# Edge phase of the graph attention kernel: residual and bias sum moved from TensorE and ScalarE to VectorE, with the scatter lag raised from five groups to six

A Trainium2 kernel in raw Bass, reviewed for correctness before it was run.

## The reference

~~~python
import numpy as np
import jax
import jax.numpy as jnp
def _softmax(x, axis=-1):
    return jax.nn.softmax(x, axis=axis)
def _gelu(x):
    return jax.nn.gelu(x, approximate=True)
def _silu(x):
    return jax.nn.silu(x)
def _sigmoid(x):
    return jax.nn.sigmoid(x)
def _layernorm(x, axis=-1, eps=1e-05):
    m = jnp.mean(x, axis=axis, keepdims=True)
    v = jnp.var(x, axis=axis, keepdims=True)
    return (x - m) / jnp.sqrt(v + eps)
def _scatter_add(tgt, idx, src, axis=0):
    return tgt.at[idx].add(src)
def _segment_sum(src, seg, n):
    return jax.ops.segment_sum(src, seg, n)
kernel_name = 'mk_gnn_resnorm_d1_gnn_r64_a435ef'
def setup_inputs(seed: int=0):
    np.random.seed(seed)
    _w = jnp.asarray
    def _rec_inputs():
        import jax
        import jax.numpy as jnp
        _gk = jax.random.key(seed)
        x = -0.000202 + 1 * jax.random.normal(jax.random.fold_in(_gk, 1), (100000, 128), jnp.float32)
        src = jax.random.randint(jax.random.fold_in(_gk, 2), (50000,), 0, 100000, jnp.int32)
        dst = jnp.minimum((100000 * jax.random.uniform(jax.random.fold_in(_gk, 3), (50000,)) ** 2.0).astype(jnp.int32), 99999)
        _o = jnp.argsort(dst, stable=True)
        src = src[_o]
        dst = dst[_o]
        edge_attr_16 = 0.00028786 + 0.999816 * jax.random.normal(jax.random.fold_in(_gk, 11), (50000, 16), jnp.float32)
        node_type_3 = jax.random.randint(jax.random.fold_in(_gk, 13), (100000,), 0, 3, jnp.int32)
        return (x, src, dst, edge_attr_16, node_type_3)
    x, src, dst, edge_attr_16, node_type_3 = _rec_inputs()
    def _L0_gnn_setup():
        import jax, jax.numpy as jnp
        import numpy as np
        N, E, C, ED = (50000, 9375, 128, 16)
        def _gat_params(key, c_in, c_out, edim):
            ks = jax.random.split(key, 6)
            s = lambda *sh: 1.0 / np.sqrt(sh[0])
            return dict(W=jax.random.normal(ks[0], (c_in, c_out), jnp.float32) * s(c_in), a_src=jax.random.normal(ks[1], (c_out,), jnp.float32) * s(c_out), a_dst=jax.random.normal(ks[2], (c_out,), jnp.float32) * s(c_out), We=jax.random.normal(ks[3], (edim, c_out), jnp.float32) * s(edim), a_edge=jax.random.normal(ks[4], (c_out,), jnp.float32) * s(c_out), b=jnp.zeros((c_out,), jnp.float32))
        def gat_conv(x, edge_index, edge_attr, W, a_src, a_dst, We, a_edge, b):
            src, dst = (edge_index[0], edge_index[1])
            n = x.shape[0]
            xs = x @ W
            al_s = xs @ a_src
            al_d = xs @ a_dst
            al_e = edge_attr @ We @ a_edge
            a = al_s[src] + al_d[dst] + al_e
            a = jnp.where(a > 0, a, 0.2 * a)
            m = jax.ops.segment_max(a, dst, num_segments=n)
            e = jnp.exp(a - m[dst])
            s = jax.ops.segment_sum(e, dst, num_segments=n)
            w = e / (s[dst] + 1e-16)
            out = jax.ops.segment_sum(w[:, None] * xs[src], dst, num_segments=n)
            return out + x + b
        key = jax.random.key(seed)
        k = jax.random.split(key, 8)
        inp = {'h': jax.random.normal(k[0], (N, C), jnp.float32), 'edge_index': jax.random.randint(k[1], (2, E), 0, N, jnp.int64), 'edge_attr': jax.random.normal(k[2], (E, ED), jnp.float32), 'node_type': jax.random.randint(k[3], (N,), 0, 3, jnp.int64)}
        for name, kk in (('v', k[4]), ('r', k[5]), ('i', k[6])):
            p = _gat_params(kk, C, C, ED)
            inp['W' + name] = p['W']
            inp['as' + name] = p['a_src']
            inp['ad' + name] = p['a_dst']
            inp['We' + name] = p['We']
            inp['ae' + name] = p['a_edge']
            inp['b' + name] = p['b']
        return inp
    _L0_gnn_all = _L0_gnn_setup()
    _L0_gnn_in = {k: v for k, v in _L0_gnn_all.items() if k in ('Wv', 'asv', 'adv', 'Wev', 'aev', 'bv', 'Wr', 'asr', 'adr', 'Wer', 'aer', 'br', 'Wi', 'asi', 'adi', 'Wei', 'aei', 'bi')}
    del _L0_gnn_all
    return {'x': x, 'src': src, 'dst': dst, 'edge_attr_16': edge_attr_16, 'node_type_3': node_type_3, 'L0_gnn_Wv': _L0_gnn_in['Wv'], 'L0_gnn_asv': _L0_gnn_in['asv'], 'L0_gnn_adv': _L0_gnn_in['adv'], 'L0_gnn_Wev': _L0_gnn_in['Wev'], 'L0_gnn_aev': _L0_gnn_in['aev'], 'L0_gnn_bv': _L0_gnn_in['bv'], 'L0_gnn_Wr': _L0_gnn_in['Wr'], 'L0_gnn_asr': _L0_gnn_in['asr'], 'L0_gnn_adr': _L0_gnn_in['adr'], 'L0_gnn_Wer': _L0_gnn_in['Wer'], 'L0_gnn_aer': _L0_gnn_in['aer'], 'L0_gnn_br': _L0_gnn_in['br'], 'L0_gnn_Wi': _L0_gnn_in['Wi'], 'L0_gnn_asi': _L0_gnn_in['asi'], 'L0_gnn_adi': _L0_gnn_in['adi'], 'L0_gnn_Wei': _L0_gnn_in['Wei'], 'L0_gnn_aei': _L0_gnn_in['aei'], 'L0_gnn_bi': _L0_gnn_in['bi']}
def reference(x, src, dst, edge_attr_16, node_type_3, L0_gnn_Wv, L0_gnn_asv, L0_gnn_adv, L0_gnn_Wev, L0_gnn_aev, L0_gnn_bv, L0_gnn_Wr, L0_gnn_asr, L0_gnn_adr, L0_gnn_Wer, L0_gnn_aer, L0_gnn_br, L0_gnn_Wi, L0_gnn_asi, L0_gnn_adi, L0_gnn_Wei, L0_gnn_aei, L0_gnn_bi):
    import jax
    import jax.numpy as jnp
    def _L0_gnn_ref(h, edge_index, edge_attr, node_type, Wv, asv, adv, Wev, aev, bv, Wr, asr, adr, Wer, aer, br, Wi, asi, adi, Wei, aei, bi):
        import jax, jax.numpy as jnp
        import numpy as np
        N, E, C, ED = (50000, 9375, 128, 16)
        def _gat_params(key, c_in, c_out, edim):
            ks = jax.random.split(key, 6)
            s = lambda *sh: 1.0 / np.sqrt(sh[0])
            return dict(W=jax.random.normal(ks[0], (c_in, c_out), jnp.float32) * s(c_in), a_src=jax.random.normal(ks[1], (c_out,), jnp.float32) * s(c_out), a_dst=jax.random.normal(ks[2], (c_out,), jnp.float32) * s(c_out), We=jax.random.normal(ks[3], (edim, c_out), jnp.float32) * s(edim), a_edge=jax.random.normal(ks[4], (c_out,), jnp.float32) * s(c_out), b=jnp.zeros((c_out,), jnp.float32))
        def gat_conv(x, edge_index, edge_attr, W, a_src, a_dst, We, a_edge, b):
            src, dst = (edge_index[0], edge_index[1])
            n = x.shape[0]
            xs = x @ W
            al_s = xs @ a_src
            al_d = xs @ a_dst
            al_e = edge_attr @ We @ a_edge
            a = al_s[src] + al_d[dst] + al_e
            a = jnp.where(a > 0, a, 0.2 * a)
            m = jax.ops.segment_max(a, dst, num_segments=n)
            e = jnp.exp(a - m[dst])
            s = jax.ops.segment_sum(e, dst, num_segments=n)
            w = e / (s[dst] + 1e-16)
            out = jax.ops.segment_sum(w[:, None] * xs[src], dst, num_segments=n)
            return out + x + b
        ov = gat_conv(h, edge_index, edge_attr, Wv, asv, adv, Wev, aev, bv)
        orr = gat_conv(h, edge_index, edge_attr, Wr, asr, adr, Wer, aer, br)
        oi = gat_conv(h, edge_index, edge_attr, Wi, asi, adi, Wei, aei, bi)
        is_var = (node_type == 0)[:, None]
        is_red = (node_type == 1)[:, None]
        out = jnp.where(is_var, ov, jnp.where(is_red, orr, oi))
        return jax.nn.relu(out)
    edge_index = jnp.stack([src, dst])
    x = _layernorm(x + _L0_gnn_ref(x, edge_index, edge_attr_16, node_type_3, L0_gnn_Wv, L0_gnn_asv, L0_gnn_adv, L0_gnn_Wev, L0_gnn_aev, L0_gnn_bv, L0_gnn_Wr, L0_gnn_asr, L0_gnn_adr, L0_gnn_Wer, L0_gnn_aer, L0_gnn_br, L0_gnn_Wi, L0_gnn_asi, L0_gnn_adi, L0_gnn_Wei, L0_gnn_aei, L0_gnn_bi), axis=-1)
    return x
_drawn_inputs = setup_inputs
def setup_inputs(seed=0):
    import zlib
    import numpy as np
    out = dict(_drawn_inputs(seed))
    spreads = {'L0_gnn_bv': (0.0, 0.313), 'L0_gnn_br': (0.0, 0.287), 'L0_gnn_bi': (0.0, 0.319)}
    factors = {'L0_gnn_asv': 8.577,
     'L0_gnn_adv': 64.0,
     'L0_gnn_Wev': 3.282,
     'L0_gnn_aev': 3.499,
     'L0_gnn_asr': 2.887,
     'L0_gnn_adr': 42.893,
     'L0_gnn_aer': 2.959,
     'L0_gnn_asi': 9.255,
     'L0_gnn_adi': 64.0,
     'L0_gnn_Wei': 3.73,
     'L0_gnn_aei': 3.653}
    for name, (base, spread) in spreads.items():
        noise = np.random.default_rng([zlib.crc32(name.encode()), seed]).standard_normal(out[name].shape)
        drawn = base * np.exp(spread * noise) if base else spread * noise
        out[name] = jnp.asarray(drawn.astype(out[name].dtype))
    for name, factor in factors.items():
        out[name] = (out[name] * factor).astype(out[name].dtype)
    return out
~~~

## The kernel before

This version passed the check below.

Parts that the change does not touch are left out, as marked.

~~~python
import concourse.bass as bass
from concourse import mybir
from contextlib import ExitStack
def gat_kernel(nc, x, src, dst, edge_attr, node_type, convs, out):
    fp32 = mybir.dt.float32
    i32 = mybir.dt.int32
    bf16 = mybir.dt.bfloat16
    ALU = mybir.AluOpType
    ACT = mybir.ActivationFunctionType
    X_AXIS = mybir.AxisListType.X
    N, C = x.shape
    E, ED = edge_attr.shape
    P = 128
    T = 3
    BIG = 1.0e30
    EPS = 1e-5
    TINY = 1e-16
    BJ = 8
    BLOCK = P * BJ
    FULL_BLOCKS = N // BLOCK
    TAIL_P = (N - FULL_BLOCKS * BLOCK) // BJ
    BLOCKS = FULL_BLOCKS + 1
    assert FULL_BLOCKS * BLOCK + TAIL_P * BJ == N
    SLOTS = 4
    BLOCK_LOOPS = FULL_BLOCKS // SLOTS
    U = 7
    LANE_EDGES = -(-E // (P * U * SLOTS)) * U * SLOTS
    GROUPS = LANE_EDGES // U
    FULL_LANES = E // LANE_EDGES
    LAST_LANE = E - FULL_LANES * LANE_EDGES
    assert FULL_LANES == P - 1 and 1 < LAST_LANE < LANE_EDGES
    PAD_DST = 1 << 17
    SKIP = 1 << 18
    assert N < PAD_DST
    RING = 28
    DIRECT = SLOTS
    LATER = GROUPS - RING - DIRECT
    assert DIRECT == SLOTS and LATER == 6 * 4 and LATER % SLOTS == 0 and RING % SLOTS == 0
    ROW = C + T
    LAG = 5
    ATTR_CHUNK = LANE_EDGES // 4
    def back(count, n):
        return max(count - n, 0) if isinstance(count, int) else count - n
    node_rows = nc.dram_tensor("node_rows", (N, ROW), fp32).ap()
    acc_rows = nc.dram_tensor("acc_rows", (P * LANE_EDGES, C), fp32).ap()
    later_rows = nc.dram_tensor("later_rows", (P * LATER * U, C), fp32).ap()\
        .rearrange("(p n) c -> p n c", n=LATER * U)
    REP = 32
    def first_rows(t, n, p):
        return t[bass.ds(n, p * BJ), :].rearrange("(p j) c -> p j c", j=BJ)
    with ExitStack() as ctx:
        def sb(name, shape, dt=fp32):
            return ctx.enter_context(nc.sbuf_tensor(name, shape, dt))
        def pb(name, n=512, dt=fp32):
            return ctx.enter_context(nc.psum_tensor(name, [P, n], dt))
        def sem(name):
            return ctx.enter_context(nc.semaphore(name))
        ident = sb("ident", [P, P])
        ident_b = sb("ident_b", [P, P], bf16)
        ones = sb("ones", [P, P])
        W3 = sb("W3", [P, T, C])
        WT = sb("WT", [P, T, C])
        We3 = sb("We3", [ED, T, C])
        WeT = sb("WeT", [P, T, ED])
# ... lines 65 to 70 left out
        g_edge = sb("g_edge", [P, T, ED])
        bias_parts = sb("bias_parts", [T * REP, BJ * C], bf16)
        src_idx = sb("src_idx", [P, LANE_EDGES], i32)
        row_idx = sb("row_idx", [P, LANE_EDGES], i32)
# ... lines 75 to 81 left out
        xs_ring = sb("xs_ring", [P, RING, U * C])
        rows = sb("rows", [P, SLOTS, BJ, ROW])
        z = sb("z", [P, SLOTS, BJ, C])
        xT = sb("xT", [P, 2, BJ * C])
# ... lines 86 to 88 left out
        own_j = sb("own_j", [BJ * T, BJ])
        onehot_all = sb("onehot_all", [P, BLOCKS, BJ * T], bf16)
        onehot3 = sb("onehot3", [P, 2, 3, REP], bf16)
        onehotT = sb("onehotT", [T * REP, 2, P], bf16)
        xst = sb("xst", [P, 2, U, C])
        px = sb("px", [P, U, C])
# ... lines 95 to 112 left out
        cin = sb("cin", [P, 4])
        types = px[:, :, :].rearrange("p a c -> p (a c)")[:, 0:BLOCKS * BJ].bitcast(i32)\
            .rearrange("p (b j) -> p b j", j=BJ)
        dI = acc[:, 0, 0:4, :].rearrange("p a c -> p (a c)")[:, 0:LANE_EDGES].bitcast(i32)
# ... lines 117 to 209 left out
        PAR_LOADS = 5 * T
        BIAS_LOADS = T
        block = ctx.enter_context(nc.Block())
        @block.sync
        def _(sp):
            def value(v):
                return v if isinstance(v, int) else sp.snap(sp.to_reg(v))
            def load_block(b, i, k, p):
                n = value(b * BLOCK)
                if not isinstance(i, int) or i > 0:
                    stored, read = value(16 * i), value(2 * (b - SLOTS + 1))
                    sp.wait_ge(s_row_out[k], stored)
                    sp.wait_ge(s_bsel_used, read)
                sp.dma_start(rows[0:p, k, :, 0:C], first_rows(x, n, p)).then_inc(s_row_in[k], 16)
            def store_rows(b, k, p):
                n, done = value(b * BLOCK), value(b + 1)
                sp.wait_ge(s_row_oh, done)
                sp.dma_start(first_rows(node_rows, n, p), rows[0:p, k, :, :]).then_inc(s_row_out[k], 16)
            def store_out(b, k, p):
                n, done = value(b * BLOCK), value(b + 1)
                sp.wait_ge(s_norm, done)
                sp.dma_start(first_rows(out, n, p), z[0:p, k, :, :]).then_inc(s_out[k], 16)
            sp.wait_ge(s_pad, 1)
            flat = src[0:FULL_LANES * LANE_EDGES].rearrange("(p j) -> p j", j=LANE_EDGES)
# ... lines 234 to 320 left out
        def _(pool):
            pool.memset(src_idx[:, :], 0).then_inc(s_pad, 1)
            pool.memset(types[:, FULL_BLOCKS, :], 0).then_inc(s_pad, 1)
            pool.memset(ident[:, :], 0.0).then_inc(s_const, 1)
            pool.memset(own_j[:, :], 1.0).then_inc(s_const, 1)
            for v in (onehot3[:, :, :, :], bias_parts[:, :]):
# ... lines 327 to 340 left out
            CHUNK_STEPS = T * (1 + ED.bit_length() - 1)
            def load_attr(c):
# ... lines 343 to 347 left out
                pool.wait_ge(s_score, 1 + CHUNK_STEPS * c)
                pool.dma_start(attr_c[0:112], full[0:112, lo:hi, :]).then_inc(s_attr, 16)
                pool.dma_start(attr_c[112:FULL_LANES], full[112:FULL_LANES, lo:hi, :]).then_inc(s_attr, 16)
                n = min(hi, LAST_LANE) - lo
                if n > 0:
# ... lines 353 to 386 left out
            def scatter_out(g):
                pool.wait_ge(e_norm, g + 1)
                for u in range(U):
                    j = g * U + u
                    pool.indirect_dma_start(
                        out=out, out_offset=bass.IndirectOffsetOnAxis(ap=out_idx[:, j:j + 1], axis=0),
                        in_=z[:, g % SLOTS, u, :], in_offset=None,
                        bounds_check=N - 1, oob_is_err=False).then_inc(s_sc[g % SLOTS], 16)
            pool.wait_ge(s_src, 48)
            def store_later(c):
# ... lines 397 to 424 left out
            for k in range(SLOTS):
                pool.wait_ge(s_row_out[k], 16 * ((BLOCKS - 1 - k) // SLOTS + 1))
            pool.wait_ge(s_idx, 1)
            for g in range(GROUPS + LAG):
                if g < SLOTS:
                    pool.wait_ge(s_bsel_used, 2 * (BLOCKS - (BLOCKS - 1 - g) % SLOTS))
                if g < GROUPS:
                    gather_rows(g)
# ... lines 433 to 440 left out
                if g == LAG:
                    for k in range(SLOTS):
                        pool.wait_ge(s_out[k], 16 * ((BLOCKS - 1 - k) // SLOTS + 1))
                if g == GROUPS + LAG - 1:
                    pool.wait_ge(e_z, GROUPS)
# ... lines 446 to 451 left out
            for k in range(SLOTS):
                pool.wait_ge(s_sc[k], 16 * U * (GROUPS // SLOTS))
            pool.wait_ge(f_act, 5)
            pool.indirect_dma_start(
                out=out, out_offset=bass.IndirectOffsetOnAxis(ap=fix_idx[:, 0:1], axis=0),
                in_=z[:, 0, 0, :], in_offset=None, bounds_check=N - 1, oob_is_err=False).then_inc(f_out, 16)
            pool.wait_ge(f_out, 16)
        @block.tensor
        def _(pe):
            def transpose(o, i, n, eye=ident):
                return nc.tensor.transpose(o, i, eye[0:n, 0:n])
            pe.wait_ge(s_onehots, 1)
# ... lines 464 to 488 left out
            for b in range(SLOTS):
# ... lines 490 to 498 left out
                if b == 3:
                    pe.wait_ge(s_setC, 1)
                    for t in range(T):
                        nc.tensor.matmul(ps_a[:, t:t + 1], lhsT=WT[:, t, :], rhs=a_src[:, t:t + 1], start=True, stop=True)
                        nc.tensor.matmul(ps_a[:, T + t:T + t + 1], lhsT=WT[:, t, :], rhs=a_dst[:, t:t + 1],
                                         start=True, stop=True)
                        last = nc.tensor.matmul(ps_a[:, 64 + t * ED:64 + (t + 1) * ED], lhsT=a_edge_bc[:, t, :],
                                                rhs=WeT[:, t, :], start=True, stop=True)
                    last.then_inc(s_setT, 1)
            with pe.Fori(1, BLOCK_LOOPS) as i:
                for k in range(SLOTS):
                    node_step(SLOTS * i + k, i, k)
            def source_transposed(g, k):
                pe.wait_ge(s_staged, g + 1)
                for h, (lo, hi) in enumerate(((0, 4), (4, U))):
                    pe.wait_ge(e_accT, back(2 * g, 3 - h))
                    pe.wait_ge(e_xdT, back(2 * g, 1 - h))
                    for u in range(lo, hi):
                        last = transpose(ps_x[h][:, (u - lo) * P:(u - lo + 1) * P], xst[:, k % 2, u, :], P)
                    last.then_inc(e_xT_ps, 1)
            def source_scores(g, k):
                pe.wait_ge(e_xT, 2 * g + 2)
                pe.wait_ge(e_al_used, g)
                for u in range(U):
                    nc.tensor.matmul(ps_a[:, u * T:(u + 1) * T], lhsT=xT[:, k % 2, u * P:(u + 1) * P],
                                     rhs=V_src[:, :], start=u == 0, stop=False)
            pe.wait_ge(s_setC, 2)
            source_transposed(0, 0)
            source_scores(0, 0)
            for b in range(SLOTS * BLOCK_LOOPS, BLOCKS):
                node_step(b, b // SLOTS, b % SLOTS)
            pe.wait_ge(s_ohT, BLOCKS)
            pe.wait_ge(s_bsel_used, 2 * BLOCKS)
            def dst_transposed(g, i, k):
                pe.wait_ge(s_gr[k], 16 * U * (i + 1))
                for h, (lo, hi) in enumerate(((0, 4), (4, U))):
                    pe.wait_ge(e_xT, 2 * g + 1 + h)
                    for u in range(lo, hi):
                        last = transpose(ps_x[h][:, (u - lo) * P:(u - lo + 1) * P], rows[:, k, u, 0:C], P)
                    last.then_inc(e_xdT_ps, 1)
            def dst_scores(g):
                pe.wait_ge(e_xdT, 2 * g + 2)
                for u in range(U):
                    last = nc.tensor.matmul(ps_a[:, u * T:(u + 1) * T], lhsT=xdT[:, u * P:(u + 1) * P],
                                            rhs=V_dst[:, :], start=False, stop=u == U - 1)
                last.then_inc(e_al, 1)
            def types_transposed(g, k):
                pe.wait_ge(e_rep, g + 1)
                pe.wait_ge(e_ohT, g)
                transpose(ps_o[0:T * REP, 0:P], onehot3[:, k % 2, :, :].rearrange("p r n -> p (r n)"), P, ident_b)\
                    .then_inc(e_ohT_ps, 1)
            def sums_transposed(g, k):
                q = k % 2
                for h, (lo, hi) in enumerate(((0, 4), (4, U))):
                    pe.wait_ge(e_xdT, 2 * g + 3 + h if not isinstance(g, int) else min(2 * g + 3 + h, 2 * GROUPS))
                    pe.wait_ge(e_acc, U * g + hi)
                    for u in range(lo, hi):
                        last = transpose(ps_x[h][:, (u - lo) * P:(u - lo + 1) * P], acc[:, q, u, :], P)
                    last.then_inc(e_accT_ps, 1)
            def apply_w(g, k, tiles):
                q = k % 2
                for u in tiles:
                    pe.wait_ge(e_accT, 2 * g + (1 if u < 4 else 2))
                    if u >= 4:
                        pe.wait_ge(e_w_used, U * g + u - 3)
                    elif u < 2:
                        pe.wait_ge(e_w_used, back(U * g, 2 - u))
                    else:
                        pe.wait_ge(e_bsel_used, 2 * g + u - 1)
                    nc.tensor.matmul(banks[u % 4][:, 0:T * C], lhsT=accT[:, q, u * P:(u + 1) * P],
                                     rhs=W3[:, :, :].rearrange("p t c -> p (t c)"), start=True, stop=True)\
                        .then_inc(e_w, 1)
            def residuals(g, k):
                pe.wait_ge(e_ohT, g + 1)
                pe.wait_ge(e_w_used, U * g)
                for h, (lo, hi) in enumerate(((0, 4), (4, U))):
                    bank = ps_b[h][:, 0:(hi - lo) * C]
                    nc.tensor.matmul(bank, lhsT=onehotT[:, k % 2, :],
                                     rhs=bias_parts[:, lo * C:hi * C], start=True, stop=False)
                    nc.tensor.matmul(bank.rearrange("p (j c) -> p j c", c=C), lhsT=ident[:, :],
                                     rhs=rows[:, k, lo:hi, 0:C], start=False, stop=True).then_inc(e_bsel, 1)
            def edge_step(g, i, k):
                known = isinstance(g, int)
                if not known or g + 1 < GROUPS:
                    dst_scores(g + 1)
                if not known or g > 0:
                    apply_w(g - 1, (k + 3) % SLOTS, (4, 5, 6))
                if not known or g < GROUPS:
                    sums_transposed(g, k)
                    residuals(g, k)
                    apply_w(g, k, (0, 1))
                    if not known or g + 2 < GROUPS:
                        source_transposed(g + 2, (k + 2) % SLOTS)
                    apply_w(g, k, (2, 3))
                    if not known or g + 1 < GROUPS:
                        types_transposed(g + 1, (k + 1) % SLOTS)
                    if not known or g + 2 < GROUPS:
                        dst_transposed(g + 2, i + (1 if k >= 2 else 0), (k + 2) % SLOTS)
                        source_scores(g + 2, (k + 2) % SLOTS)
            dst_transposed(0, 0, 0)
            dst_scores(0)
            source_transposed(1, 1)
            source_scores(1, 1)
            types_transposed(0, 0)
            dst_transposed(1, 0, 1)
            for g in range(SLOTS):
                edge_step(g, 0, g)
            with pe.Fori(1, GROUPS // SLOTS - 1) as i:
                for k in range(SLOTS):
                    edge_step(SLOTS * i + k, i, k)
            for g in range(GROUPS - SLOTS, GROUPS + 1):
                edge_step(g, g // SLOTS, g % SLOTS)
            pe.wait_ge(f_dve, 1)
            for c in range(5):
                last = transpose(ps_x[c // 4][0:1, (c % 4) * P:(c % 4 + 1) * P], cols[:, c:c + 1], P)
            last.then_inc(f_pe, 1)
            pe.wait_ge(f_dve, 3)
            nc.tensor.matmul(ps_b[0][:, :], lhsT=ones[0:1, :], rhs=xT[0:1, 1, 0:4 * P], start=True, stop=True)
            nc.tensor.matmul(ps_b[1][:, 0:1], lhsT=xT[0:1, 1, 4 * P:5 * P], rhs=ones[0:1, 0:1],
                             start=True, stop=True).then_inc(f_pe, 1)
            transpose(ps_w[0][:, 0:P], acc[:, (GROUPS - 1) % 2, U - 1, :], P)
            pe.wait_ge(f_head, 16)
# ... lines 621 to 625 left out
            pe.wait_ge(f_dve, 4)
            nc.tensor.matmul(ps_w[1][:, 0:T * C], lhsT=accT[:, 0, 0:P], rhs=W3[:, :, :].rearrange("p t c -> p (t c)"),
                             start=True, stop=True).then_inc(f_pe, 1)
            pe.wait_ge(f_act, 3)
            nc.tensor.matmul(ps_a[:, 0:C], lhsT=onehotT[:, 0, :], rhs=bias_parts[:, 0:C],
                             start=True, stop=True).then_inc(f_pe, 1)
        @block.scalar
        def _(act):
            def copy(o, i):
                return nc.scalar.activation(o, i, ACT.Copy)
            def normalise(zz, q, first, n, p, done):
# ... lines 637 to 642 left out
            def size(b):
                return P if not isinstance(b, int) or b < FULL_BLOCKS else TAIL_P
            def types_copied(b, k):
                p = size(b)
                act.wait_ge(s_ohT_ps, back(b, 1))
                act.wait_ge(s_row_oh, b + 1)
                copy(onehot3[0:p, k % 2, :, 0:BJ * T].rearrange("p r (j t) -> p r j t", t=T),
                     rows[0:p, k, :, C:ROW].unsqueeze(1).to_broadcast([p, 3, BJ, T])).then_inc(s_rep, 1)
            def types_out(b, k):
                p = size(b)
                act.wait_ge(s_ohT_ps, b + 1)
                act.wait_ge(s_bsel, back(2 * b, 2))
                copy(onehotT[:, k % 2, 0:p], ps_o[0:T * REP, 0:p]).then_inc(s_ohT, 1)
            def rows_types(b, i, k):
                act.wait_ge(s_row_in[k], 16 * (i + 1))
                copy(rows[0:size(b), k, :, C:ROW], onehot_all[0:size(b), b, :]
                     .rearrange("p (j t) -> p j t", t=T)).then_inc(s_row_oh, 1)
            def deviations(b, k):
# ... lines 661 to 666 left out
            def node_step(b, i, k):
                known = isinstance(b, int)
                if not known or b > 0:
                    deviations(b - 1, (k + 3) % SLOTS)
                if not known or b + 1 < BLOCKS:
                    types_out(b + 1, (k + 1) % SLOTS)
                if not known or b + 2 < BLOCKS:
                    rows_types(b + 2, i + (1 if k >= 2 else 0), (k + 2) % SLOTS)
                    types_copied(b + 2, (k + 2) % SLOTS)
                if not known or b > 0:
# ... lines 677 to 680 left out
            types_copied(1, 1)
            types_out(0, 0)
            for b in range(SLOTS):
                node_step(b, 0, b)
            with act.Fori(1, BLOCK_LOOPS) as i:
                for k in range(SLOTS):
                    node_step(SLOTS * i + k, i, k)
            act.wait_ge(s_idx, 1)
            def stage(g, slot, k):
                act.wait_ge(s_xs, g + 1)
                act.wait_ge(e_xT_ps, back(2 * g, 2))
                act.wait_ge(e_px, back(U * g, U))
                copy(xst[:, k % 2, :, :].rearrange("p u c -> p (u c)"), xs_ring[:, slot, :]).then_inc(s_staged, 1)
            def source_out(g, k):
                act.wait_ge(e_al, back(g, 1))
                for h, (lo, hi) in enumerate(((0, 4), (4, U))):
                    act.wait_ge(e_xT_ps, 2 * g + h + 1)
                    copy(xT[:, k % 2, lo * P:hi * P], ps_x[h][:, 0:(hi - lo) * P]).then_inc(e_xT, 1)
            stage(0, 0, 0)
            stage(1, 1, 1)
            source_out(0, 0)
            for b in range(SLOTS * BLOCK_LOOPS, BLOCKS + 1):
                node_step(b, b // SLOTS, b % SLOTS)
            act.wait_ge(s_bsel, 2 * BLOCKS)
            for k in range(SLOTS):
                act.wait_ge(s_out[k], 16 * ((BLOCKS - 1 - k) // SLOTS + 1))
            def types_copied(g, i, k):
                act.wait_ge(s_gr[k], 16 * U * (i + 1))
                copy(onehot3[:, k % 2, :, 0:U * T].rearrange("p r (j t) -> p r j t", t=T),
                     rows[:, k, 0:U, C:ROW].unsqueeze(1).to_broadcast([P, 3, U, T])).then_inc(e_rep, 1)
            def types_out(g, k):
                act.wait_ge(e_ohT_ps, g + 1)
                act.wait_ge(e_bsel, back(2 * g, 2))
                copy(onehotT[:, k % 2, :], ps_o[0:T * REP, 0:P]).then_inc(e_ohT, 1)
            def dst_out(g):
                act.wait_ge(e_al, g)
                for h, (lo, hi) in enumerate(((0, 4), (4, U))):
                    act.wait_ge(e_xdT_ps, 2 * g + h + 1)
                    copy(xdT[:, lo * P:hi * P], ps_x[h][:, 0:(hi - lo) * P]).then_inc(e_xdT, 1)
            def acc_out(g, k, h):
                lo, hi = (0, 4) if h == 0 else (4, U)
                act.wait_ge(e_accT_ps, 2 * g + h + 1)
                if h == 0:
                    act.wait_ge(e_w, back(U * g, U))
                copy(accT[:, k % 2, lo * P:hi * P], ps_x[h][:, 0:(hi - lo) * P]).then_inc(e_accT, 1)
            def residuals_out(g, i, k):
                act.wait_ge(s_sc[k], 16 * U * i)
                for h, (lo, hi) in enumerate(((0, 4), (4, U))):
                    act.wait_ge(e_bsel, 2 * g + h + 1)
                    copy(z[:, k, lo:hi, :], ps_b[h][:, 0:(hi - lo) * C].rearrange("p (j c) -> p j c", c=C))\
                        .then_inc(e_bsel_used, 1)
            def weights(g, k):
                q = k % 2
                act.wait_ge(e_expo, g + 1)
                nc.scalar.activation(fp[:, q, :, :], expo[:, q, :, :], ACT.Exp).then_inc(e_exp, 1)
            def weighted(g, k):
                q = k % 2
                act.wait_ge(e_exp, g + 1)
                act.wait_ge(e_acc, U * g)
                for u in range(U):
                    nc.scalar.activation(px[:, u, :], xst[:, q, u, :], ACT.Copy,
                                         scale=fp[:, q, 1, u:u + 1]).then_inc(e_px, 1)
            def edge_std(g, k):
                act.wait_ge(e_var, g + 1)
                nc.scalar.activation(std[:, k % 2, 0:U], st[:, k % 2, 4, 0:U], ACT.Sqrt, bias=eps[:, :])\
                    .then_inc(e_std, 1)
            def edge_norm(g, k):
                act.wait_ge(e_norm_par, g + 1)
                normalise(z[:, k], k % 2, 0, U, P, e_norm)
            def edge_step(g, i, k):
                known = isinstance(g, int)
                if not known or g >= 2:
                    edge_std(g - 2, (k + 2) % SLOTS)
                if not known or g + 2 < GROUPS:
                    stage(g + 2, (g + 2) % RING, (k + 2) % SLOTS)
                if not known or g < GROUPS:
                    acc_out(g, k, 0)
                if not known or g >= 2:
                    edge_norm(g - 2, (k + 2) % SLOTS)
                if not known or g < GROUPS:
                    acc_out(g, k, 1)
                    residuals_out(g, i, k)
                if not known or g + 2 < GROUPS:
                    source_out(g + 2, (k + 2) % SLOTS)
                if not known or g + 1 < GROUPS:
                    types_copied(g + 1, i + (1 if k == SLOTS - 1 else 0), (k + 1) % SLOTS)
                    weights(g + 1, (k + 1) % SLOTS)
                if not known or g + 2 < GROUPS:
                    dst_out(g + 2)
                if not known or g + 1 < GROUPS:
                    weighted(g + 1, (k + 1) % SLOTS)
                    types_out(g + 1, (k + 1) % SLOTS)
            dst_out(0)
            source_out(1, 1)
            types_copied(0, 0, 0)
            weights(0, 0)
            dst_out(1)
            weighted(0, 0)
            types_out(0, 0)
            for g in range(SLOTS):
                edge_step(g, 0, g)
            with act.Fori(1, GROUPS // SLOTS - 1) as i:
                for k in range(SLOTS):
                    edge_step(SLOTS * i + k, i, k)
            for g in range(GROUPS - SLOTS, GROUPS + 2):
                edge_step(g, g // SLOTS, g % SLOTS)
            act.wait_ge(f_dve, 2)
            nc.scalar.activation(xT[0:1, 1, 0:4 * P], xT[0:1, 0, 0:4 * P], ACT.Exp).then_inc(f_act, 1)
            act.wait_ge(f_rows, 16)
            copy(onehot3[:, 0, :, 0:T], rows[:, 0, 0:1, C:ROW].to_broadcast([P, 3, T])).then_inc(f_act, 1)
            act.wait_ge(f_pe, 4)
            copy(onehotT[:, 0, :], ps_o[0:T * REP, 0:P]).then_inc(f_act, 1)
            act.wait_ge(f_dve, 5)
            nc.scalar.activation(std[:, 0, 0:1], st[:, 0, 4, 0:1], ACT.Sqrt, bias=eps[:, :]).then_inc(f_act, 1)
            act.wait_ge(f_dve, 6)
            act.wait_ge(s_sc[0], 16 * U * (GROUPS // SLOTS))
            normalise(z[:, 0], 0, 0, 1, P, f_act)
        @block.vector
        def _(dve):
# ... lines 800 to 820 left out
            dve.wait_ge(s_const, 7)
            o.link(nc.vector.tensor_copy(ident_b[:, :], ident[:, :]))
            dve.wait_ge(s_bias, 16 * BIAS_LOADS)
            dve.wait_ge(s_pad, 4)
            for r in range(3):
                o.link(nc.vector.tensor_copy(bias_split[:, r, :], bias_rows[:, :]))
                if r < 2:
                    o.link(tt(bias_rows[:, :], bias_rows[:, :], bias_split[:, r, :], ALU.subtract))
                o.done(tt(bias_parts[r * REP:r * REP + BJ * T, :].rearrange("p (j c) -> p j c", c=C),
                          bias_split[:, r, :].unsqueeze(1).to_broadcast([BJ * T, BJ, C]),
                          own_j[:, :].unsqueeze(2).to_broadcast([BJ * T, BJ, C]), ALU.mult))
# ... lines 832 to 914 left out
            def node_step(b, i, k):
# ... lines 916 to 921 left out
                def residual(h):
                    dve.wait_ge(s_bsel, 2 * b + h + 1)
                    stt(z[0:p, k, 4 * h:4 * h + 4, :],
                        banks[2 * q + h][0:p, :].rearrange("p (j c) -> p j c", c=C), 0.0,
                        rows[0:p, k, 4 * h:4 * h + 4, 0:C], ALU.max, ALU.add).then_inc(s_bsel_used, 1)
                if this:
                    dve.wait_ge(s_out[k], 16 * i)
                    dve.wait_ge(s_row_in[k], 16 * (i + 1))
                    residual(0)
# ... lines 931 to 957 left out
            with dve.Fori(2, BLOCK_LOOPS) as i:
                for k in range(SLOTS):
                    node_step(SLOTS * i + k, i, k)
            for b in range(SLOTS * BLOCK_LOOPS, BLOCKS + 1):
                node_step(b, b // SLOTS, b % SLOTS)
            dve.wait_ge(s_norm, BLOCKS)
            dve.wait_ge(s_score, 61)
            for k in range(SLOTS):
                dve.wait_ge(s_out[k], 16 * ((BLOCKS - 1 - k) // SLOTS + 1))
            nc.vector.memset(acc[:, 1, U - 1, :], 0.0).then_inc(e_zero, 1)
            dve.wait_ge(e_zero, 1)
            def columns(t, g, n=U):
                return t[:, bass.ds(g * U, n)]
            def exponents(g, i, k, o, part):
                q = k % 2
                sc = score[:, q, 0:U]
# ... lines 974 to 980 left out
                if part == 1:
                    dve.wait_ge(e_al_used, g + 1)
                    o.done(tt(prod[:, q, 0:U, :], prod[:, q, 0:U, :], rows[:, k, 0:U, C:ROW], ALU.mult))
                    return
                o.wait()
# ... lines 986 to 994 left out
                elif part == 6:
                    o.done(tt(expo[:, q, 0, :], expo[:, q, 0, :], M_new, ALU.subtract))
                else:
                    tt(expo[:, q, 1, :], sc, M_new, ALU.subtract).then_inc(e_expo, 1)
            def state_sums(g, q):
                dve.wait_ge(e_exp, g + 1)
                nc.vector.tensor_tensor_scan(S_all[:, bass.ds(g * U + 1, U)], fp[:, q, 0, :], fp[:, q, 1, :],
                                             columns(S_all, g, 1), ALU.mult, ALU.add).then_inc(e_scan, 1)
            def add_source(g, q, u):
                before = acc[:, q, u - 1, :] if u else acc[:, 1 - q, U - 1, :]
                dve.wait_ge(e_px, U * g + u + 1)
                dve.wait_ge(e_acc, U * g + u)
                stt(acc[:, q, u, :], before, fp[:, q, 0, u:u + 1], px[:, u, :], ALU.mult, ALU.add)\
                    .then_inc(e_acc, 1)
            def divisors(g, k, o, part):
                q = k % 2
                if part == 0:
                    dve.wait_ge(e_scan, g + 1)
                    o.done(ts(rs[:, 0:U], S_all[:, bass.ds(g * U + 1, U)], TINY, None, ALU.add))
                elif part == 1:
                    o.wait()
                    o.done(nc.vector.reciprocal(rs[:, 0:U], rs[:, 0:U]))
                else:
                    o.wait()
                    o.done(tt(kk[:, q, :, :], rows[:, k, 0:U, C:ROW],
                              rs[:, 0:U].unsqueeze(2).to_broadcast([P, U, T]), ALU.mult))
            def edge_step(g, i, k):
                known = isinstance(g, int)
                this, last = not known or g < GROUPS, not known or 0 < g <= GROUPS
                before, ahead = not known or g > 1, not known or g + 1 < GROUPS
                q, lk, nk = k % 2, (k + 3) % SLOTS, (k + 1) % SLOTS
                ni = i + (1 if k == SLOTS - 1 else 0)
                sums = Order(e_dve_b, 3 * g, 3)
                norm = Order(e_dve_n, g - 2, 1)
                outs = Order(e_dve_c, 25 * (g - 1), 25)
                expos = Order(e_dve_a, 6 * (g + 1), 6)
                if this:
                    state_sums(g, q)
                    dve.wait_ge(e_accT_ps, back(2 * g, 2))
                    dve.wait_ge(s_keep[q], 16 * (2 * i + k // 2))
                if last:
                    dve.wait_ge(e_bsel_used, 2 * g)
                added = {}
                rounds = [(tiles, t) for tiles in ((0, 1), (2, 3), (4, 5, 6)) for t in range(T)]
                for r, (tiles, t) in enumerate(rounds):
                    if this and 1 <= r <= U:
                        add_source(g, q, r - 1)
                    for u in tiles if last else ():
                        if t == 0:
                            dve.wait_ge(e_w, U * (g - 1) + u + 1)
                        else:
                            dve.wait_ge(e_dve_c, added[u])
                        ins = stt(z[:, lk, u, :], banks[u % 4][:, t * C:(t + 1) * C], kk[:, 1 - q, u, t:t + 1],
                                  z[:, lk, u, :], ALU.mult, ALU.add)
                        if t < T - 1:
                            added[u] = outs.done(ins)
                        else:
                            ins.then_inc(e_w_used, 1)
                    if this and 2 <= r < 5:
                        divisors(g, k, sums, r - 2)
                    if before and r == 5:
                        dve.wait_ge(e_std, g - 1)
                        norm_scale(norm, q, U)
                    if before and r == 6:
                        norm_bias(norm, q, U, e_norm_par)
                if ahead:
                    exponents(g + 1, ni, nk, expos, 0)
                if last:
                    dve.wait_ge(e_w_used, U * g)
                    stt(z[:, lk, 0:U, :], z[:, lk, 0:U, :], 0.0, rows[:, lk, 0:U, 0:C], ALU.max, ALU.add)\
                        .then_inc(e_z, 1)
                if ahead:
                    exponents(g + 1, ni, nk, expos, 1)
                if last:
                    dve.wait_ge(e_z, g)
                for u in range(U):
                    if ahead and u < 6:
                        exponents(g + 1, ni, nk, expos, 2 + u)
                    if last:
                        block_statistics(outs, z[:, lk], 1 - q, (u,), P)
                if last:
                    variances(outs, 1 - q, U, e_var)
            def lane_states(o):
                hM = px[:, 0:4, :].rearrange("p a c -> p (a c)")[:, 0:LANE_EDGES]
                for c, v in ((2, M_all), (3, S_all)):
                    o.link(tt(hM, v[:, 1:], head_end[:, :], ALU.mult))
                    o.link(nc.vector.tensor_reduce(cols[:, c:c + 1], hM, X_AXIS, ALU.add))
                    o.link(nc.vector.tensor_copy(cols[:, c - 2:c - 1], v[:, LANE_EDGES:]))
                dve.sem_inc(f_dve, 1)
            o = Order(e_dve_a, 0)
            for part in range(8):
                exponents(0, 0, 0, o, part)
            for g in range(SLOTS):
                edge_step(g, 0, g)
            with dve.Fori(1, GROUPS // SLOTS - 1) as i:
                for k in range(SLOTS):
                    edge_step(SLOTS * i + k, i, k)
            for g in range(GROUPS - SLOTS, GROUPS):
                edge_step(g, g // SLOTS, g % SLOTS)
            lane_states(Order(s_dve_states, 0))
            for g in range(GROUPS, GROUPS + 2):
                edge_step(g, g // SLOTS, g % SLOTS)
# ... lines 1097 to 1130 left out
            whole = accT[:, 0, 0:P]
            o.done(nc.vector.tensor_copy(xT[:, 0, 0:4 * P], ps_b[0][:, :]))
            o.done(nc.vector.reciprocal(rs[:, 0:1], ps_b[1][:, 0:1]))
            o.done(nc.vector.memset(carry[:, 0:1], 0.0))
            o.wait()
# ... lines 1136 to 1142 left out
            dve.wait_ge(f_rows, 16)
            o.link(ts(kk[:, 0, 0, :], rows[:, 0, 0, C:ROW], rs[:, 0:1], None, ALU.mult))
            dve.wait_ge(f_pe, 6)
            dve.wait_ge(s_sc[0], 16 * U * (GROUPS // SLOTS))
            o.link(tt(z[:, 0, 0, :], ps_a[:, 0:C], rows[:, 0, 0, 0:C], ALU.add))
            for t in range(T):
                o.link(stt(z[:, 0, 0, :], ps_w[1][:, t * C:(t + 1) * C], kk[:, 0, 0, t:t + 1], z[:, 0, 0, :],
                           ALU.mult, ALU.add))
            o.link(stt(z[:, 0, 0, :], z[:, 0, 0, :], 0.0, rows[:, 0, 0, 0:C], ALU.max, ALU.add))
            block_statistics(o, z[:, 0], 0, (0,), P)
            variances(o, 0, 1, f_dve)
# ... lines 1154 to 1156 left out
_PARAMS = ("W", "as", "ad", "We", "ae", "b")
def kernel(**inputs):
# ... lines 1159 to 1163 left out
    def given(name):
        a = np.ascontiguousarray(inputs[name])
        arrays[f"in_{name}_dram"] = a
        return nc.dram_tensor(f"in_{name}_dram", a.shape, mybir.dt.from_np(a.dtype), kind="ExternalInput").ap()
# ... lines 1168 to 1170 left out
    out = nc.dram_tensor("out_0_dram", shape, mybir.dt.float32, kind="ExternalOutput").ap()
# ... lines 1172 to 1175 left out
~~~

## The change

The edge phase needs x[dst] plus the per-type bias in `z` before the weighted messages are added. TensorE used to form this sum with an identity matmul over `rows`, and ScalarE copied it out of PSUM. Now TensorE multiplies only the type one-hots with the bias parts, and one VectorE add per half joins that bank with `rows` and writes `z`. This takes two fp32 matmuls per group off TensorE and two copies off ScalarE, and `LAG = 6` lets row gathers run further ahead of the scatters.

~~~diff
--- before.py
+++ after.py
@@ -36,9 +36,9 @@
     DIRECT = SLOTS
     LATER = GROUPS - RING - DIRECT
     assert DIRECT == SLOTS and LATER == 6 * 4 and LATER % SLOTS == 0 and RING % SLOTS == 0
     ROW = C + T
-    LAG = 5
+    LAG = 6
     ATTR_CHUNK = LANE_EDGES // 4
     def back(count, n):
         return max(count - n, 0) if isinstance(count, int) else count - n
     node_rows = nc.dram_tensor("node_rows", (N, ROW), fp32).ap()
@@ -567,26 +567,23 @@
                         pe.wait_ge(e_bsel_used, 2 * g + u - 1)
                     nc.tensor.matmul(banks[u % 4][:, 0:T * C], lhsT=accT[:, q, u * P:(u + 1) * P],
                                      rhs=W3[:, :, :].rearrange("p t c -> p (t c)"), start=True, stop=True)\
                         .then_inc(e_w, 1)
-            def residuals(g, k):
+            def biases(g, k):
                 pe.wait_ge(e_ohT, g + 1)
                 pe.wait_ge(e_w_used, U * g)
                 for h, (lo, hi) in enumerate(((0, 4), (4, U))):
-                    bank = ps_b[h][:, 0:(hi - lo) * C]
-                    nc.tensor.matmul(bank, lhsT=onehotT[:, k % 2, :],
-                                     rhs=bias_parts[:, lo * C:hi * C], start=True, stop=False)
-                    nc.tensor.matmul(bank.rearrange("p (j c) -> p j c", c=C), lhsT=ident[:, :],
-                                     rhs=rows[:, k, lo:hi, 0:C], start=False, stop=True).then_inc(e_bsel, 1)
+                    nc.tensor.matmul(ps_b[h][:, 0:(hi - lo) * C], lhsT=onehotT[:, k % 2, :],
+                                     rhs=bias_parts[:, lo * C:hi * C], start=True, stop=True).then_inc(e_bsel, 1)
             def edge_step(g, i, k):
                 known = isinstance(g, int)
                 if not known or g + 1 < GROUPS:
                     dst_scores(g + 1)
                 if not known or g > 0:
                     apply_w(g - 1, (k + 3) % SLOTS, (4, 5, 6))
                 if not known or g < GROUPS:
                     sums_transposed(g, k)
-                    residuals(g, k)
+                    biases(g, k)
                     apply_w(g, k, (0, 1))
                     if not known or g + 2 < GROUPS:
                         source_transposed(g + 2, (k + 2) % SLOTS)
                     apply_w(g, k, (2, 3))
@@ -701,10 +698,8 @@
             source_out(0, 0)
             for b in range(SLOTS * BLOCK_LOOPS, BLOCKS + 1):
                 node_step(b, b // SLOTS, b % SLOTS)
             act.wait_ge(s_bsel, 2 * BLOCKS)
-            for k in range(SLOTS):
-                act.wait_ge(s_out[k], 16 * ((BLOCKS - 1 - k) // SLOTS + 1))
             def types_copied(g, i, k):
                 act.wait_ge(s_gr[k], 16 * U * (i + 1))
                 copy(onehot3[:, k % 2, :, 0:U * T].rearrange("p r (j t) -> p r j t", t=T),
                      rows[:, k, 0:U, C:ROW].unsqueeze(1).to_broadcast([P, 3, U, T])).then_inc(e_rep, 1)
@@ -722,14 +717,8 @@
                 act.wait_ge(e_accT_ps, 2 * g + h + 1)
                 if h == 0:
                     act.wait_ge(e_w, back(U * g, U))
                 copy(accT[:, k % 2, lo * P:hi * P], ps_x[h][:, 0:(hi - lo) * P]).then_inc(e_accT, 1)
-            def residuals_out(g, i, k):
-                act.wait_ge(s_sc[k], 16 * U * i)
-                for h, (lo, hi) in enumerate(((0, 4), (4, U))):
-                    act.wait_ge(e_bsel, 2 * g + h + 1)
-                    copy(z[:, k, lo:hi, :], ps_b[h][:, 0:(hi - lo) * C].rearrange("p (j c) -> p j c", c=C))\
-                        .then_inc(e_bsel_used, 1)
             def weights(g, k):
                 q = k % 2
                 act.wait_ge(e_expo, g + 1)
                 nc.scalar.activation(fp[:, q, :, :], expo[:, q, :, :], ACT.Exp).then_inc(e_exp, 1)
@@ -758,9 +747,8 @@
                 if not known or g >= 2:
                     edge_norm(g - 2, (k + 2) % SLOTS)
                 if not known or g < GROUPS:
                     acc_out(g, k, 1)
-                    residuals_out(g, i, k)
                 if not known or g + 2 < GROUPS:
                     source_out(g + 2, (k + 2) % SLOTS)
                 if not known or g + 1 < GROUPS:
                     types_copied(g + 1, i + (1 if k == SLOTS - 1 else 0), (k + 1) % SLOTS)
@@ -1017,8 +1005,13 @@
                 else:
                     o.wait()
                     o.done(tt(kk[:, q, :, :], rows[:, k, 0:U, C:ROW],
                               rs[:, 0:U].unsqueeze(2).to_broadcast([P, U, T]), ALU.mult))
+            def residuals(g, k, h):
+                lo, hi = (0, 4) if h == 0 else (4, U)
+                dve.wait_ge(e_bsel, 2 * g + h + 1)
+                tt(z[:, k, lo:hi, :], ps_b[h][:, 0:(hi - lo) * C].rearrange("p (j c) -> p j c", c=C),
+                   rows[:, k, lo:hi, 0:C], ALU.add).then_inc(e_bsel_used, 1)
             def edge_step(g, i, k):
                 known = isinstance(g, int)
                 this, last = not known or g < GROUPS, not known or 0 < g <= GROUPS
                 before, ahead = not known or g > 1, not known or g + 1 < GROUPS
@@ -1064,13 +1057,20 @@
                     stt(z[:, lk, 0:U, :], z[:, lk, 0:U, :], 0.0, rows[:, lk, 0:U, 0:C], ALU.max, ALU.add)\
                         .then_inc(e_z, 1)
                 if ahead:
                     exponents(g + 1, ni, nk, expos, 1)
+                if this:
+                    dve.wait_ge(s_sc[k], 16 * U * i)
+                    residuals(g, k, 0)
+                if ahead:
+                    exponents(g + 1, ni, nk, expos, 2)
+                if this:
+                    residuals(g, k, 1)
                 if last:
                     dve.wait_ge(e_z, g)
                 for u in range(U):
-                    if ahead and u < 6:
-                        exponents(g + 1, ni, nk, expos, 2 + u)
+                    if ahead and u < 5:
+                        exponents(g + 1, ni, nk, expos, 3 + u)
                     if last:
                         block_statistics(outs, z[:, lk], 1 - q, (u,), P)
                 if last:
                     variances(outs, 1 - q, U, e_var)
~~~

## The check

The check is the build for the chip, then a run in the instruction-level simulator with its race detector on. The run must end, and the outputs must be finite and agree with the reference within bounds. The ways it can end:

A. it passes
B. a data race: two accesses to the same memory (SBUF, PSUM or DRAM) that nothing orders, a PSUM bank conflict among them
C. a semaphore race: a wait that different increments can meet, or an increment or clear that is not ordered with a wait and can change what the wait sees
D. deadlock or hang: instructions wait on each other for ever, whether the build finds the cycle, the simulator stops, or the run times out
E. NaN or inf turns up in an output or on the way
F. wrong values: finite, but they differ from the reference by more than the check allows
G. a read of memory that was never written or still holds another tile's data, or an access out of bounds
H. the build refuses the kernel: no space, an operand or instruction that the hardware rules do not allow, or a check of the builder such as low-precision accumulation
I. the chip stops the program with an error

## The review, before the run

The sizes are LANE_EDGES = 392, GROUPS = 56, SLOTS = 4 and U = 7. The dynamic loops run i = 1..12 and the tail covers g = 52..55.

**Scatter lag and the z ring (least trusted).** VectorE now stops on `dve.wait_ge(s_sc[k], 16 * U * i)`, so residuals(g) needs scatter g-4 to have landed.
- With LAG 6, Pool issues that scatter in its iteration g+2, behind gather_rows(g+2).
- That gather reuses the rows slot of group g-2. Its last reader is the ReLU `stt` that raises `e_z`, in VectorE step g-1. The gather's own wait is not shown, but even `e_z` >= g would be met, because the ReLU of step g precedes the new wait.
- The scatter also needs `e_norm` >= g-3, from ScalarE step g-2. That needs `e_norm_par` from VectorE step g-2.
- Concretely, residuals(4) waits for scatter 0, behind gather_rows(6), which needs the ReLU of group 2 in step 3. There is no cycle; by this reasoning a lag of 8 would close one.

**s_sc counts.** Groups 0..3 wait for 0, the loop for 112·i, and the tail for 112·13. Scatter g follows `e_norm` g+1, which follows this same wait, so a later group's increments cannot satisfy it early.

**PSUM ps_b.** The waits in `apply_w` show that tiles 2 and 3 use these banks.
- `biases` waits `e_w_used, U * g`, so every tile of g-1 has been read.
- VectorE reads half h after `e_bsel` 2g+h+1.
- Tiles 2 and 3 wait for `e_bsel_used` 2g+1 and 2g+2.
- While one half is read, TensorE can touch only the other bank.
- Each bias matmul is now a complete group with `start=True, stop=True`, at 512 or 384 columns, within one bank.

**Cross-engine cycle.** In step g, VectorE needs four things, among others, before residuals(g).
- Tiles 4 to 6 of g-1 and dst_scores(g+1) are at the head of TensorE step g.
- `e_std` is at the head of ScalarE step g.
- biases(g) precedes the TensorE wait on `e_bsel_used`.

ScalarE step g-1 needs types_transposed(g), which waits only for residuals(g-1). source_transposed(g+2) also precedes that TensorE wait. Nothing waits on itself.

**rows.** VectorE's new read has no direct `s_gr` wait in the new lines. TensorE waited for `s_gr[k]` in dst_transposed(g), before the matmul that raises `e_bsel`, so the order is transitive. The read finishes before `e_z`, because step g+1 waits `e_bsel_used, 2 * g` before its `stt` chain.

**z.** For groups 0..3, VectorE has already waited for all `s_out[k]` before the edge phase, so ScalarE's removed wait is covered. Its first edge write of `z` follows `e_norm_par`. Pool still waits for `s_out` at `g == LAG`, before scatter 0. The message `stt` waits for both halves.

**onehotT and onehot3.** types_out(g) keeps `e_bsel` >= 2g-2, which protects the two-slot reuse without the deleted ScalarE wait. In the fixup, `f_pe` 4 comes after the last bias matmul in TensorE order.

**Exponent chain.** Parts 0, 1 and 2 come first, then `u < 5` gives 3..7, so all eight run once in order. `Order(e_dve_a, 6 * (g + 1), 6)` still holds. Moving part 2 ahead of the `e_z` wait is harmless, since that wait guards z statistics.

**End of loops.** At g = 55, `this` is true and `ahead` false, so both residual halves run. Step 56 waits for 112 `e_bsel_used`, and 112 are produced. Pool's range and its final tests follow LAG.

**Operands and numerics.** The add takes one PSUM and one SBUF input, both starting at partition 0, with [P,4,C] or [P,3,C] on every side. The PSUM page of the Trainium skill allows one PSUM tensor input per VectorE instruction. The sum is the same, with x added directly in fp32.

Remaining risk lies in Pool lines not shown that could wait more tightly than `e_z`, and in VectorE register use inside the loop.

Chances: A 86%, B 4%, C 2%, D 4%, E 0.5%, F 1.5%, G 0.5%, H 1%, I 0.5%.

Forecast: A

## The result

The version passed the check.

## Which parts matter

Each of these was run through the same check:

- the change without its part at lines 726 to 731 (from `def residuals_out(g, i, k):`) of the kernel before: passed the check

## Why

The pass fits a plain reading: the work changed engine, and every wait that guarded it moved with it or is covered by another.

**The `z` slot and the scatter.** `z[:, k]` is read by the scatter of group g-4 before residuals(g) overwrites it. The wait now stands in VectorE, ahead of the first add: `dve.wait_ge(s_sc[k], 16 * U * i)`. Each slot gets 112 per group, so trip i asks for the i scatters already made on that slot. A scatter of group g needs `e_norm` g+1, which comes after this wait, so no later increment can fill the count.

**The lag.** Taking `LAG` as the distance from gather to scatter, scatter g-4 is issued after the gather of group g+2. That gather reuses the `rows` slot of group g-2, whose ReLU `stt` raises `e_z` in VectorE step g-1, before the new wait in step g. The new wait therefore stands after the release that this gather needs, and the scatter's own `e_norm` count comes from VectorE and ScalarE steps g-2.

If the gather waits on `e_z`, a lag of 8 would put the gather of group g+4 ahead of that scatter. That gather would need the ReLU of group g, which stands in VectorE step g+1, after the wait in step g. This would hang (not run).

**The PSUM banks.** `biases` waits `pe.wait_ge(e_w_used, U * g)` before writing `ps_b`. VectorE reads half h after `e_bsel` 2g+h+1. TensorE waits `pe.wait_ge(e_bsel_used, 2 * g + u - 1)` before tiles 2 and 3. Both halves still raise `e_bsel` and `e_bsel_used` once, so these counts keep their meaning with a new producer. Had the add lost its `.then_inc(e_bsel_used, 1)`, tiles 2 and 3 would have waited for ever (not run).

**The accumulation flags.** The bias matmul used to open a group that the identity matmul closed. It now stands alone with `start=True, stop=True`, so it does not add onto old bank contents.

**`rows`.** VectorE's read has no direct gather wait in the new lines. TensorE waited for `s_gr[k]` in dst_transposed(g), before the matmul that raises `e_bsel`. The read ends before the slot is released, because the next step makes `dve.wait_ge(e_bsel_used, 2 * g)` before its ReLU raises `e_z`.

**The removed ScalarE wait on `s_out`.** VectorE waits for all four `s_out[k]` before the edge phase and now makes the first edge write to `z`. ScalarE's first edge write follows `e_norm_par`, which VectorE raises.

**The exponent parts.** Parts 0, 1 and 2 are issued singly, and the loop now runs `u < 5` with `3 + u`, ending at part 7. Leaving the old bounds would have issued part 2 twice (not run).

**Numbers.** The same sum is formed, with x added in fp32 on VectorE instead of through an identity matmul.

**What the evidence does not settle.** The run with one part left out restored only the definition of `residuals_out` on ScalarE. Its call stayed removed, so that function was never used, and the run says nothing about the ordering. The new placement with a lag of 5 was not run, so the pass does not show whether 6 matters. The gather's own wait is not printed; the lag argument holds if it is no stricter than the release by the ReLU, and the `rows` argument if it is no looser.

## On a chip

The pass says nothing about speed: whether VectorE has room for two more PSUM reads per group is open, and nothing shown settles it. The PSUM page of the Trainium skill says that two engines in one bank and quadrant at once raise an error. Here, in the edge steps, it is the `e_bsel`, `e_bsel_used`, `e_w` and `e_w_used` waits in the code that keep TensorE and VectorE apart in `ps_b`.

## The review in hindsight

The forecast was right. The deciding step was the walk through Pool's order: "residuals(4) waits for scatter 0, behind gather_rows(6), which needs the ReLU of group 2 in step 3." It placed the new VectorE wait after the release that this gather needs, with numbers, and so argued against the deadlock that moving the wait and raising `LAG` could have made.

The review also traced the `rows` read through `e_bsel` back to `s_gr[k]`, and found the VectorE wait on `s_out[k]` that covers the one deleted from ScalarE. It kept its remaining doubt on the Pool lines that are not printed, the gather's wait among them, and on VectorE register use. Its phrase "which waits only for residuals(g-1)" leaves out `e_rep` and `e_ohT`, for which types_transposed also waits.

## What to carry to other kernels

When work moves to another engine, list every wait the old engine made for it, and find for each either the same wait on the new engine or a chain of semaphores that implies it. When the new engine now waits for a DMA, write out the issuing queue's order and check that neither that DMA nor anything ahead of it depends on work that stands after the new wait. When a matmul is dropped from an accumulation group, check that the remaining ones still open and close the group.
